# Macaron layer: half FFN, causal attention, half FFN, block-quantised FFN operands

A Trainium2 kernel in raw Bass, and a series of changes to it. Each change is traced through the code, then its result is given.

The kernel first quantises and transposes the three FFN weights into `gu_hi`, `gu_lo`, `dn_hi` and `dn_lo`, then keeps all of `x` in SBUF through a half FFN, a causal attention and a second half FFN. Each FFN runs pairs of 128-row tiles through a software pipeline in `run_steps`: LayerNorm, quantisation in blocks of 16, gate and up matmuls, SiLU, a second quantisation and the down matmul. Attention runs groups of four heads through `run_groups`, with `LT` and `RT` holding bf16 parts of the normalised rows and `prob` the exponentials. Every engine has its own stream, and order between engines, as well as between dependent instructions of one engine, comes from counting semaphores whose awaited values are mostly computed from the pair or group index. Scratch buffers are carved from one `arena`, and PSUM banks are shared between stages.

## The inputs

The reference program's inputs, by name, type and shape:

~~~text
L0_attn_x: float32 [16, 512, 256]
L0_ffn_w_gate: float32 [704, 256]
L0_ffn_w_up: float32 [704, 256]
L0_ffn_w_down: float32 [256, 704]
~~~

## The kernel

This version passes the check below.

~~~python
from contextlib import ExitStack
import numpy as np
import concourse.bass as bass
from concourse import mybir
F32 = mybir.dt.float32
F32R = mybir.dt.float32r
BF16 = mybir.dt.bfloat16
ALU = mybir.AluOpType
ACT = mybir.ActivationFunctionType
AX_X = mybir.AxisListType.X
ds = bass.ds
P = 128
BLK = 16
MAGIC = float(2.0 ** 22)
NUDGE = 1.0 + 2.0 ** -21
TINY = 1e-12
EPS = 1e-5
def macaron_kernel(nc, x_dram, wg_dram, wu_dram, wd_dram, out_dram):
    B, S, D = x_dram.shape
    I = wg_dram.shape[0]
    NT = B * S // P
    NPAIR = NT // 2
    KD = D // P
    NI = -(-I // P)
    IR = I - (NI - 1) * P
    HALF = I // 2
    XB, HB = D // BLK, I // BLK
    assert KD == 2 and NI == 6 and IR == 64 and HALF <= 512
    HD = 16
    H = D // HD
    TPS = S // P
    GH = 4
    NG = H // GH
    NGRP = B * NG
    assert TPS == 4 and NG == 4
    LPART = [0, 0, 0, 1, 1, 1, 2, 2]
    RPART = [0, 1, 2, 0, 1, 2, 0, 1]
    LROW = {0: 0, 1: 3, 2: 6}
    ctx = ExitStack()
    with ctx:
        def sb(name, shape, dt=F32):
            return ctx.enter_context(nc.sbuf_tensor(name, shape, dt))
        def sem(name):
            return ctx.enter_context(nc.semaphore(name))
        duo = [ctx.enter_context(nc.psum_tensor(f"duo{i}", [P, 2, 512], F32)) for i in range(3)]
        bank = [duo[2][:, 0, :], duo[2][:, 1, :]]
        bank += [ctx.enter_context(nc.psum_tensor(f"bank{i}", [P, 512], F32))[:, :] for i in (6, 7)]
        x = sb("x", [P, NT, D])
        gu_hi = sb("gu_hi", [P, KD, 2 * I], F32R)
        gu_lo = sb("gu_lo", [P, KD, 2 * I], F32R)
        dn_hi = sb("dn_hi", [P, NI, D], F32R)
        dn_lo = sb("dn_lo", [P, NI, D], F32R)
        xT_hi = sb("xT_hi", [P, 2, KD, P], F32R)
        xT_lo = sb("xT_lo", [P, 2, KD, P], F32R)
        hT_hi = sb("hT_hi", [P, 2, NI, P], F32R)
        hT_lo = sb("hT_lo", [P, 2, NI - 1, P], F32R)
        ident = sb("ident", [P, P])
        ident_bf = sb("ident_bf", [P, P], BF16)
        causal = sb("causal", [P, P])
        neg_half = sb("neg_half", [P, 4])
        stats = sb("stats", [P, 4, 6])
        mv = sb("mv", [P, 4, 2])
        veps = sb("veps", [P, 4])
        rstd = sb("rstd", [P, 4])
        newton = sb("newton", [P, 4])
        ARENA = 20992
        arena = sb("arena", [P, ARENA])
        class Carve:
            def __init__(self, at=0):
                self.at = at
            def __call__(self, shape, dt=F32):
                n = int(np.prod(shape))
                words = n if dt == F32 else (n + 1) // 2
                v = arena[:, self.at:self.at + words]
                self.at += words
                assert self.at <= ARENA, self.at
                if dt != F32:
                    v = v.bitcast(dt)
                names = "abcd"[:len(shape)]
                if len(shape) > 1:
                    v = v.rearrange(f"p ({' '.join(names)}) -> p {' '.join(names)}",
                                    **{k: s for k, s in zip(names[1:], shape[1:])})
                return v
        cv = Carve()
        xh = cv([2, D])
        x_max, x_rs, x_ns = cv([2 * XB]), cv([2 * XB]), cv([2 * XB])
        x_den = cv([2 * XB])
        x_n, x_y, x_q = cv([2 * D]), cv([2 * D]), cv([2 * D])
        x_mag, x_code = cv([2 * D], BF16), cv([2 * D], BF16)
        silu = cv([2, HALF])
        h_at = cv.at
        h = cv([2, 2, I])
        h_max, h_den, h_rs, h_ns = (cv([2, HB]) for _ in range(4))
        h_n, h_y = cv([2, I]), cv([2, I])
        hq_at = cv.at
        h_q = cv([2, 2, I])
        h_mag, h_code = cv([2, I], BF16), cv([2, I], BF16)
        GUW = NI * D
        DW = KD * I
        WCOLS = [GUW, GUW, DW]
        WOFF = [0, GUW, 2 * GUW]
        w_src = cv([2 * GUW + DW])
        w_max, w_den, w_rs, w_ns = (cv([GUW // BLK]) for _ in range(4))
        w_n = Carve(hq_at)([GUW])
        cv = Carve(h_at)
        w_mag, w_code = cv([GUW], BF16), cv([GUW], BF16)
        cv = Carve()
        vext = cv([2, TPS, H, 32])
        ltok = cv([2, TPS, GH, P], BF16)
        a_res = cv([TPS, GH, HD])
        LT = cv([NG, GH, S], BF16)
        RT = cv([NG, GH, S], BF16)
        prob = [cv([GH, S - kt * P]) for kt in range(TPS)]
        oT = cv([S])
        rsum = cv([TPS, GH])
        ctxo = cv([2, TPS, GH, HD])
        const_ready = sem("const_ready")
        passed = sem("passed")
        w_loaded = sem("w_loaded")
        wsem = {k: sem("w_" + k) for k in ("cleared", "max", "den", "rs", "ns", "n", "mag", "y", "code",
                                            "quant", "turned", "hi", "lo")}
        x_loaded = [sem("x_loaded0"), sem("x_loaded1")]
        stored = [sem("stored0"), sem("stored1")]
        NAMES = ("ln_bn", "ln_stats", "ln_var", "ln_pow", "ln_nt", "ln_rstd", "ln_done",
                 "x_max", "x_den", "x_rs", "x_ns", "x_norm", "x_mag", "x_y", "x_code", "x_quant",
                 "x_turned", "xT_hi", "xT_lo", "gu", "silu", "h_mul",
                 "h_max", "h_den", "h_rs", "h_ns", "h_norm", "h_mag", "h_y", "h_code", "h_quant",
                 "h_turned", "hT_hi", "hT_lo", "y", "x_added")
        ffn_sem = [{k: sem(f"f{f}_{k}") for k in NAMES} for f in range(2)]
        ANAMES = ("ln_bn", "ln_stats", "ln_var", "ln_pow", "ln_nt", "ln_rstd", "ln_done",
                  "ones", "part_a", "res_a", "part_b", "part_c", "l_turned", "l_copied",
                  "scores", "probs", "mask_p", "mask_v", "pv", "o_copied", "o_turned", "rsum", "ctx", "x_added")
        at = {k: sem("a_" + k) for k in ANAMES}
        r_loaded = [sem("r_loaded0"), sem("r_loaded1")]
        self_p = sem("self_p")
        def at_least(eng, s, v):
            if not (isinstance(v, int) and v <= 0):
                eng.wait_ge(s, v)
        def apart(eng):
            eng.sem_inc(passed, 1)
        def blocks(v):
            return v.rearrange("p (n b) -> p n b", b=BLK)
        def per_block(v, n):
            return v.rearrange("p (n b) -> p n b", b=1).broadcast_to([P, n, BLK])
        class Step:
            def __init__(self, j, u, first=None):
                self.j, self.u, self.s = j, u, 2 * j + u
                self.least = self.s if first is None else first
            def has(self, lag, n):
                return not isinstance(self.s, int) or 0 <= self.s - lag < n
            def half(self, k):
                return self.j + (self.u + k) // 2
        LAG = 3
        def run_steps(eng, step):
            for s in range(-1, 4):
                step(Step(s // 2, s % 2))
            with eng.Fori(2, NPAIR // 2 - 1) as j:
                for u in range(2):
                    step(Step(j, u))
            for s in range(NPAIR - 2, NPAIR + LAG):
                step(Step(s // 2, s % 2))
        def ffn_sync(sp, f):
            if f == 0:
                xs = x_dram.rearrange("b s d -> (b s) d").rearrange("(t p) d -> p t d", p=P)
                with sp.Fori(0, NPAIR // 2) as j:
                    for u in range(2):
                        sp.wait_ge(x_loaded[u], 16 * j)
                        apart(sp)
                        sp.dma_start(x[:, ds(4 * j + 2 * u, 2), :],
                                     xs[:, ds(4 * j + 2 * u, 2), :]).then_inc(x_loaded[u], 16)
            else:
                os_ = out_dram.rearrange("b s d -> (b s) d").rearrange("(t p) d -> p t d", p=P)
                with sp.Fori(0, NPAIR // 2) as j:
                    for u in range(2):
                        sp.wait_ge(ffn_sem[1]["x_added"], 2 * j + u + 1)
                        apart(sp)
                        sp.wait_ge(stored[u], 16 * j)
                        apart(sp)
                        sp.dma_start(os_[:, ds(4 * j + 2 * u, 2), :],
                                     x[:, ds(4 * j + 2 * u, 2), :]).then_inc(stored[u], 16)
                for u in range(2):
                    sp.wait_ge(stored[u], 16 * (NPAIR // 2))
        def ffn_tensor(pe, f):
            q = ffn_sem[f]
            pT, h4, h2, pY = bank[0], bank[1], bank[2], bank[3]
            def turn_h(g, t, par):
                T = 2 * g + t
                pe.wait_ge(q["h_quant"], T + 1)
                at_least(pe, q["hT_lo"], 2 * T - 1)
                for k in range(4):
                    mm = pe.transpose(h4[:, k * P:(k + 1) * P], h_q[:, par, t, k * P:(k + 1) * P], ident[:, :])
                mm.then_inc(q["h_turned"], 1)
                at_least(pe, q["hT_lo"], 2 * T)
                pe.transpose(h2[:, 0:P], h_q[:, par, t, 4 * P:5 * P], ident[:, :])
                pe.transpose(h2[0:IR, P:2 * P], h_q[:, par, t, 5 * P:I], ident[:, :]).then_inc(q["h_turned"], 1)
            def gate_up(d, u):
                t, c = divmod(u, 2)
                if u == 0:
                    pe.wait_ge(q["xT_lo"], d + 1)
                at_least(pe, q["h_mul"], 4 * d + u - 1)
                gate, up = duo[u % 2][:, 0, 0:HALF], duo[u % 2][:, 1, 0:HALF]
                gc, uc = c * HALF, I + c * HALF
                for k in range(KD):
                    for o, col in ((gate, gc), (up, uc)):
                        pe.matmul(o, xT_hi[:, t, k, :], gu_hi[:, k, col:col + HALF], start=(k == 0), stop=False)
                        pe.matmul(o, xT_hi[:, t, k, :], gu_lo[:, k, col:col + HALF], start=False, stop=False)
                    for o, col in ((gate, gc), (up, uc)):
                        mm = pe.matmul(o, xT_lo[:, t, k, :], gu_hi[:, k, col:col + HALF], start=False,
                                       stop=(k == KD - 1))
                mm.then_inc(q["gu"], 1)
            def turn_x(a):
                pe.wait_ge(q["x_quant"], a + 1)
                at_least(pe, q["xT_lo"], a)
                for i in range(4):
                    mm = pe.transpose(pT[:, i * P:(i + 1) * P], x_q[:, i * P:(i + 1) * P], ident[:, :])
                mm.then_inc(q["x_turned"], 1)
            def down(g):
                at_least(pe, q["x_added"], g)
                for t in range(2):
                    pe.wait_ge(q["hT_lo"], 4 * g + 2 * t + 2)
                    o = pY[:, t * D:(t + 1) * D]
                    for k in range(NI):
                        pe.matmul(o, hT_hi[:, t, k, :], dn_hi[:, k, :], start=(k == 0), stop=False)
                        mm = pe.matmul(o, hT_hi[:, t, k, :], dn_lo[:, k, :], start=False, stop=(k == NI - 1))
                        if k < NI - 1:
                            pe.matmul(o, hT_lo[:, t, k, :], dn_hi[:, k, :], start=False, stop=False)
                mm.then_inc(q["y"], 1)
            def step(st):
                s, par = st.s, (st.u + 1) % 2
                g = st.has(3, NPAIR)
                d = st.has(1, NPAIR)
                if g:
                    turn_h(s - 3, 0, par)
                if d:
                    gate_up(s - 1, 0)
                    gate_up(s - 1, 1)
                if g:
                    turn_h(s - 3, 1, par)
                if d:
                    gate_up(s - 1, 2)
                    gate_up(s - 1, 3)
                if st.has(0, NPAIR):
                    turn_x(s)
                if g:
                    down(s - 3)
            run_steps(pe, step)
        def ffn_scalar(act, f):
            q = ffn_sem[f]
            pT, h4, h2 = bank[0], bank[1], bank[2]
            def h_mag_(e, t):
                act.wait_ge(q["h_norm"], 2 * e + t + 1)
                at_least(act, q["h_code"], 2 * e + t - 1)
                act.activation(h_mag[:, t, :], h_n[:, t, :], ACT.Abs, scale=MAGIC).then_inc(q["h_mag"], 1)
            def h_hi(g, t):
                T = 2 * g + t
                act.wait_ge(q["h_turned"], 2 * T + 1)
                act.activation(hT_hi[:, t, 0:4, :], h4[:, :].rearrange("p (k n) -> p k n", k=4),
                               ACT.Copy).then_inc(q["hT_hi"], 1)
                act.wait_ge(q["h_turned"], 2 * T + 2)
                act.activation(hT_hi[:, t, 4, :], h2[:, 0:P], ACT.Copy)
                act.activation(hT_hi[0:IR, t, 5, :], h2[0:IR, P:2 * P], ACT.Copy).then_inc(q["hT_hi"], 1)
            def gate(d, u):
                act.wait_ge(q["gu"], 4 * d + u + 1)
                act.activation(silu[:, u % 2, :], duo[u % 2][:, 0, 0:HALF], ACT.Silu).then_inc(q["silu"], 1)
            def x_hi(a):
                act.wait_ge(q["x_turned"], a + 1)
                act.activation(xT_hi[:, :, :, :], pT[:, :].rearrange("p (t k n) -> p t k n", t=2, k=KD),
                               ACT.Copy).then_inc(q["xT_hi"], 1)
            def x_mag_(n):
                act.wait_ge(q["x_norm"], n + 1)
                at_least(act, q["x_code"], n)
                act.activation(x_mag, x_n, ACT.Abs, scale=MAGIC).then_inc(q["x_mag"], 1)
            def step(st):
                s = st.s
                e, g, d = st.has(2, NPAIR), st.has(3, NPAIR), st.has(1, NPAIR)
                if e:
                    h_mag_(s - 2, 0)
                if g:
                    h_hi(s - 3, 0)
                if e:
                    h_mag_(s - 2, 1)
                if d:
                    gate(s - 1, 0)
                    gate(s - 1, 1)
                if g:
                    h_hi(s - 3, 1)
                if d:
                    gate(s - 1, 2)
                    gate(s - 1, 3)
                if st.has(-1, NPAIR):
                    x_mag_(s + 1)
                if st.has(0, NPAIR):
                    x_hi(s)
            run_steps(act, step)
        def rstd_steps(pool, q, n, base):
            pool.wait_ge(q["ln_stats"], base + 1)
            apart(pool)
            v, r, t = veps[:, 0:n], rstd[:, 0:n], newton[:, 0:n]
            pool.tensor_scalar(v, mv[:, 0:n, 1], EPS, None, ALU.add).then_inc(q["ln_var"], 1)
            pool.wait_ge(q["ln_var"], base + 1)
            pool.tensor_tensor(r, v, neg_half[:, 0:n], ALU.pow).then_inc(q["ln_pow"], 1)
            pool.wait_ge(q["ln_pow"], base + 1)
            pool.tensor_tensor(t, r, r, ALU.mult).then_inc(q["ln_nt"], 1)
            pool.wait_ge(q["ln_nt"], 3 * base + 1)
            pool.tensor_tensor(t, t, v, ALU.mult).then_inc(q["ln_nt"], 1)
            pool.wait_ge(q["ln_nt"], 3 * base + 2)
            apart(pool)
            pool.tensor_scalar(t, t, -0.5, 1.5, ALU.mult, ALU.add).then_inc(q["ln_nt"], 1)
            pool.wait_ge(q["ln_nt"], 3 * base + 3)
            pool.tensor_tensor(r, r, t, ALU.mult).then_inc(q["ln_rstd"], 1)
        def ffn_pool(pool, f):
            q = ffn_sem[f]
            def x_quant(a):
                pool.wait_ge(q["x_code"], a + 1)
                at_least(pool, q["x_turned"], a)
                pool.tensor_tensor(blocks(x_q), blocks(x_code), per_block(x_ns, 2 * XB),
                                   ALU.mult).then_inc(q["x_quant"], 1)
            def h_quant(e, t, par):
                pool.wait_ge(q["h_code"], 2 * e + t + 1)
                at_least(pool, q["h_turned"], 4 * (e - 2) + 2 * t + 2)
                pool.tensor_tensor(blocks(h_q[:, par, t, :]), blocks(h_code[:, t, :]),
                                   per_block(h_ns[:, t, :], HB), ALU.mult).then_inc(q["h_quant"], 1)
            def x_norm(n):
                pool.wait_ge(q["x_rs"], n + 1)
                at_least(pool, q["x_quant"], n)
                apart(pool)
                pool.tensor_scalar(x_ns, x_max, -1.0 / 6.0, -TINY, ALU.mult, ALU.min).then_inc(q["x_ns"], 1)
                pool.tensor_tensor(blocks(x_n), xh.rearrange("p t (n b) -> p (t n) b", b=BLK),
                                   per_block(x_rs, 2 * XB), ALU.mult).then_inc(q["x_norm"], 1)
            def h_norm(d, t, par):
                pool.wait_ge(q["h_rs"], 2 * d + t + 1)
                at_least(pool, q["h_quant"], 2 * d + t - 1)
                apart(pool)
                pool.tensor_scalar(h_ns[:, t, :], h_max[:, t, :], -1.0 / 6.0, -TINY, ALU.mult,
                                   ALU.min).then_inc(q["h_ns"], 1)
                pool.tensor_tensor(blocks(h_n[:, t, :]), blocks(h[:, par, t, :]),
                                   per_block(h_rs[:, t, :], HB), ALU.mult).then_inc(q["h_norm"], 1)
            def step(st):
                s = st.s
                e, d, n = st.has(2, NPAIR), st.has(1, NPAIR), st.has(-1, NPAIR)
                if st.has(0, NPAIR):
                    pool.wait_ge(q["x_ns"], s + 1)
                    x_quant(s)
                if n:
                    rstd_steps(pool, q, 2, s + 1)
                if e:
                    pool.wait_ge(q["h_ns"], 2 * (s - 2) + 2)
                    h_quant(s - 2, 0, st.u)
                    h_quant(s - 2, 1, st.u)
                if d:
                    h_norm(s - 1, 0, (st.u + 1) % 2)
                if n:
                    x_norm(s + 1)
                if d:
                    h_norm(s - 1, 1, (st.u + 1) % 2)
            run_steps(pool, step)
        def ffn_vector(dve, f):
            q = ffn_sem[f]
            pT, h4, h2, pY = bank[0], bank[1], bank[2], bank[3]
            def ln_stats(n, st):
                if f == 0:
                    dve.wait_ge(x_loaded[(st.u + 1) % 2], 16 * (st.half(1) + 1))
                for t in range(2):
                    bn = dve.bn_stats(stats[:, t, :], x[:, ds(2 * n + t, 1), :].rearrange("p t d -> p (t d)"))
                bn.then_inc(q["ln_bn"], 1)
                dve.wait_ge(q["ln_bn"], n + 1)
                apart(dve)
                dve.bn_aggr(mv[:, 0, :], stats[:, 0, :])
                dve.bn_aggr(mv[:, 1, :], stats[:, 1, :]).then_inc(q["ln_stats"], 1)
            def ln_apply(n):
                dve.wait_ge(q["ln_rstd"], n + 1)
                at_least(dve, q["x_norm"], n)
                for t in range(2):
                    op = dve.tensor_scalar(xh[:, t, :], x[:, ds(2 * n + t, 1), :].rearrange("p t d -> p (t d)"),
                                           mv[:, t, 0:1], rstd[:, t:t + 1], ALU.subtract, ALU.mult)
                op.then_inc(q["ln_done"], 1)
            def factors(src, mx, den, rs, key, i):
                dve.tensor_reduce(mx, src, AX_X, ALU.max, apply_absolute_value=True).then_inc(q[key + "_max"], 1)
                dve.wait_ge(q[key + "_max"], i + 1)
                dve.tensor_scalar(den, mx, NUDGE / 6.0, NUDGE * TINY, ALU.mult, ALU.max).then_inc(q[key + "_den"], 1)
                dve.wait_ge(q[key + "_den"], i + 1)
                dve.reciprocal(rs, den).then_inc(q[key + "_rs"], 1)
            def x_factors(n):
                dve.wait_ge(q["ln_done"], n + 1)
                factors(xh.rearrange("p t (n b) -> p (t n) b", b=BLK), x_max, x_den, x_rs, "x", n)
            def h_factors(d, t, par):
                dve.wait_ge(q["h_mul"], 4 * d + 2 * t + 2)
                at_least(dve, q["h_norm"], 2 * d + t - 1)
                factors(blocks(h[:, par, t, :]), h_max[:, t, :], h_den[:, t, :], h_rs[:, t, :], "h", 2 * d + t)
            def grid(mag, xn, y, code, key, i, done):
                dve.wait_ge(q[key + "_mag"], i + 1)
                dve.scalar_tensor_tensor(out=y, in0=mag, scalar=1.5 * MAGIC, in1=xn, op0=ALU.max,
                                         op1=ALU.add).then_inc(q[key + "_y"], 1)
                dve.wait_ge(q[key + "_y"], i + 1)
                at_least(dve, q[key + "_quant"], done)
                dve.scalar_tensor_tensor(out=code, in0=mag, scalar=1.5 * MAGIC, in1=y, op0=ALU.max,
                                         op1=ALU.subtract).then_inc(q[key + "_code"], 1)
            def h_lo(g, t):
                T = 2 * g + t
                dve.wait_ge(q["hT_hi"], 2 * T + 1)
                dve.tensor_tensor(hT_lo[:, t, 0:4, :], h4[:, :].rearrange("p (k n) -> p k n", k=4),
                                  hT_hi[:, t, 0:4, :].bitcast(F32), ALU.subtract).then_inc(q["hT_lo"], 1)
                dve.wait_ge(q["hT_hi"], 2 * T + 2)
                dve.tensor_tensor(hT_lo[:, t, 4, :], h2[:, 0:P], hT_hi[:, t, 4, :].bitcast(F32), ALU.subtract)
                dve.tensor_tensor(hT_hi[IR:P, t, 5, :], h2[0:IR, P:2 * P], hT_hi[0:IR, t, 5, :].bitcast(F32),
                                  ALU.subtract).then_inc(q["hT_lo"], 1)
            def h_mul(d, u, par):
                t, c = divmod(u, 2)
                at_least(dve, q["h_norm"], 2 * (d - 2) + t + 1)
                dve.wait_ge(q["silu"], 4 * d + u + 1)
                dve.tensor_tensor(h[:, par, t, c * HALF:(c + 1) * HALF], silu[:, u % 2, :],
                                  duo[u % 2][:, 1, 0:HALF], ALU.mult).then_inc(q["h_mul"], 1)
            def x_lo(a):
                dve.wait_ge(q["xT_hi"], a + 1)
                dve.tensor_tensor(xT_lo[:, :, :, :], pT[:, :].rearrange("p (t k n) -> p t k n", t=2, k=KD),
                                  xT_hi[:, :, :, :].bitcast(F32), ALU.subtract).then_inc(q["xT_lo"], 1)
            def add_y(g):
                dve.wait_ge(q["y"], g + 1)
                xp = x[:, ds(2 * g, 2), :]
                dve.scalar_tensor_tensor(out=xp, in0=pY[:, :].rearrange("p (t d) -> p t d", t=2), scalar=0.5,
                                         in1=xp, op0=ALU.mult, op1=ALU.add).then_inc(q["x_added"], 1)
            def step(st):
                s = st.s
                par = (st.u + 1) % 2
                e, d, g = st.has(2, NPAIR), st.has(1, NPAIR), st.has(3, NPAIR)
                if st.has(-1, NPAIR):
                    ln_stats(s + 1, st)
                if st.has(0, NPAIR):
                    grid(x_mag, x_n, x_y, x_code, "x", s, s)
                if st.has(4, NPAIR):
                    add_y(s - 4)
                if e:
                    grid(h_mag[:, 0, :], h_n[:, 0, :], h_y[:, 0, :], h_code[:, 0, :], "h", 2 * s - 4, 2 * s - 5)
                if g:
                    h_lo(s - 3, 0)
                if d:
                    h_mul(s - 1, 0, par)
                if e:
                    grid(h_mag[:, 1, :], h_n[:, 1, :], h_y[:, 1, :], h_code[:, 1, :], "h", 2 * s - 3, 2 * s - 4)
                if d:
                    h_mul(s - 1, 1, par)
                    h_factors(s - 1, 0, par)
                if g:
                    h_lo(s - 3, 1)
                if st.has(-1, NPAIR):
                    ln_apply(s + 1)
                    x_factors(s + 1)
                if d:
                    h_mul(s - 1, 2, par)
                    h_mul(s - 1, 3, par)
                    h_factors(s - 1, 1, par)
                if st.has(0, NPAIR):
                    x_lo(s)
            run_steps(dve, step)
            add_y(NPAIR - 1)
        class Grp:
            def __init__(self, j, c):
                self.j, self.c, self.G = j, c, 8 * j + c
            def has(self, k):
                return not isinstance(self.G, int) or 0 <= self.G + k < NGRP
            def seq(self, k):
                m = (self.c + k) // 4
                return 2 * self.j + m, m % 2
        def run_groups(eng, step):
            for c in (-3, -2, -1):
                step(Grp(0, c))
            for c in range(8):
                step(Grp(0, c))
            with eng.Fori(1, NGRP // 8 - 1) as j:
                for c in range(8):
                    step(Grp(j, c))
            for c in range(8):
                step(Grp(NGRP // 8 - 1, c))
            step(Grp(NGRP // 8, 0))
        def attn_sync(sp):
            def step(st):
                k = st.G + 2
                if st.has(2):
                    g, slot = (st.c + 2) % 4, (st.c + 2) % 2
                    sp.wait_ge(at["l_copied"], 2 * k + 2)
                    apart(sp)
                    at_least(sp, at["scores"], 8 * (k - 3))
                    apart(sp)
                    at_least(sp, r_loaded[slot], 128 * st_half(st))
                    apart(sp)
                    for r, part in enumerate(RPART):
                        sp.dma_start(RT[HD * r:HD * r + HD, g, :, :],
                                     LT[HD * LROW[part]:HD * LROW[part] + HD, g, :, :]).then_inc(r_loaded[slot], 16)
            def st_half(st):
                return 4 * st.j + (st.c + 2) // 2
            run_groups(sp, step)
        def attn_tensor(pe):
            pO, pT = bank[2], bank[3]
            def turn_l(st, v):
                k = st.G + 2
                g, slot = (st.c + 2) % 4, (st.c + 2) % 2
                if v == 0:
                    pe.wait_ge(at["part_c"], k + 1)
                at_least(pe, at["l_copied"], 2 * k + v)
                at_least(pe, at["ctx"], st.G - 1 if v == 0 else st.G)
                o = pT[:, :].bitcast(BF16).rearrange("p (h n) -> p h n", h=2)
                for hh in range(2):
                    for t in range(TPS):
                        mm = pe.transpose(o[:, hh, t * P:(t + 1) * P], ltok[:, slot, t, 2 * v + hh, :], ident_bf[:, :])
                mm.then_inc(at["l_turned"], 1)
            def score(st, kt, hp):
                n = 8 * st.G + 2 * kt + hp
                g = st.c % 4
                if kt == 0 and hp == 0:
                    pe.wait_ge(r_loaded[st.c % 2], 128 * (4 * st.j + st.c // 2 + 1))
                pos = 2 * kt + hp
                at_least(pe, at["probs"], n - {0: 1, 1: 1, 2: 4}.get(pos, 2))
                w = S - kt * P
                for hh in range(2):
                    hd = 2 * hp + hh
                    mm = pe.matmul(duo[pos % 3][:, hh, 0:w], LT[:, g, hd, kt * P:(kt + 1) * P],
                                   RT[:, g, hd, kt * P:S], start=True, stop=True)
                mm.then_inc(at["scores"], 1)
            def pv(st, kt, k):
                G = st.G + k
                _, par = st.seq(k)
                g = (st.c + k) % 4
                un = 4 * G + kt
                pe.wait_ge(at["mask_v"], un + 1)
                pe.wait_ge(at["mask_p"], un + 1)
                if kt == 0:
                    at_least(pe, at["o_copied"], G)
                for j in range(GH):
                    mm = pe.matmul(pO[32 * j:32 * j + 32, kt * P:S], vext[:, par, kt, GH * g + j, :],
                                   prob[kt][:, j, :], start=(kt == 0), stop=(kt == TPS - 1))
                mm.then_inc(at["pv"], 1)
            def turn_o(st):
                pe.wait_ge(at["o_copied"], st.G)
                at_least(pe, at["l_copied"], 2 * st.G + 5 if st.has(2) else 2 * NGRP)
                at_least(pe, at["ctx"], st.G - 1)
                for t in range(TPS):
                    mm = pe.transpose(pT[:, t * P:(t + 1) * P], oT[:, t * P:(t + 1) * P], ident[:, :])
                mm.then_inc(at["o_turned"], 1)
            def step(st):
                cur, prev, nxt = st.has(0), st.has(-1), st.has(2)
                if cur:
                    score(st, 0, 0)
                    score(st, 0, 1)
                if prev:
                    pv(st, 3, -1)
                if nxt:
                    turn_l(st, 0)
                if cur:
                    score(st, 1, 0)
                    score(st, 1, 1)
                    pv(st, 0, 0)
                if prev:
                    turn_o(st)
                if cur:
                    score(st, 2, 0)
                    score(st, 2, 1)
                    pv(st, 1, 0)
                if nxt:
                    turn_l(st, 1)
                if cur:
                    score(st, 3, 0)
                    score(st, 3, 1)
                    pv(st, 2, 0)
            run_groups(pe, step)
        def attn_scalar(act):
            def step(st):
                if not st.has(0):
                    return
                for kt in range(TPS):
                    un = 4 * st.G + kt
                    at_least(act, at["pv"], un - 3)
                    for hp in range(2):
                        w = S - kt * P
                        act.wait_ge(at["scores"], 2 * un + hp + 1)
                        act.activation(prob[kt][:, 2 * hp:2 * hp + 2, :], duo[(2 * kt + hp) % 3][:, :, 0:w], ACT.Exp,
                                       scale=float(HD) ** -0.5).then_inc(at["probs"], 1)
            run_groups(act, step)
        def attn_pool(pool):
            def part_a(st):
                k = st.G + 3
                _, par = st.seq(3)
                g, slot = (st.c + 3) % 4, (st.c + 3) % 2
                bseq = st.seq(3)[0]
                pool.wait_ge(at["ln_done"], bseq + 1)
                at_least(pool, at["l_turned"], 2 * (k - 1))
                apart(pool)
                src = vext[:, par, :, GH * g:GH * g + GH, 0:HD]
                for r in range(3):
                    op = pool.tensor_copy(ltok[:, slot, :, :, HD * r:HD * r + HD], src)
                op.then_inc(at["part_a"], 1)
            def part_b(st):
                slot = (st.c + 3) % 2
                pool.wait_ge(at["res_a"], st.G + 4)
                apart(pool)
                for r in range(3, 6):
                    op = pool.tensor_copy(ltok[:, slot, :, :, HD * r:HD * r + HD], a_res)
                op.then_inc(at["part_b"], 1)
            def mask(st, kt):
                un = 4 * st.G + kt
                pool.wait_ge(at["probs"], 2 * un + 1)
                apart(pool)
                pd = prob[kt][:, 0:2, 0:P]
                pool.affine_select(out=pd, in_=pd, compare_op=ALU.is_ge, fill=0.0, base=0,
                                   pattern=[[0, 2], [1, P]], channel_multiplier=-1).then_inc(at["mask_p"], 1)
            def add(st):
                bseq = st.seq(-1)[0]
                g, slot = (st.c - 1) % 4, (st.c - 1) % 2
                pool.wait_ge(at["ctx"], st.G)
                xs = x[:, ds(TPS * bseq, TPS), GH * HD * g:GH * HD * (g + 1)]
                pool.tensor_tensor(xs, xs, ctxo[:, slot, :, :, :].rearrange("p t h d -> p t (h d)"),
                                   ALU.add).then_inc(at["x_added"], 1)
            def step(st):
                cur = st.has(0)
                if st.c % 4 == 0 and st.has(4):
                    rstd_steps(pool, at, 4, st.seq(4)[0])
                if not isinstance(st.G, int) or st.G > -3:
                    pass
                elif st.G == -3:
                    rstd_steps(pool, at, 4, 0)
                if cur:
                    mask(st, 0)
                if st.has(3):
                    part_a(st)
                if cur:
                    mask(st, 1)
                if st.has(3):
                    part_b(st)
                if cur:
                    mask(st, 2)
                if st.has(-1):
                    add(st)
                if cur:
                    mask(st, 3)
            run_groups(pool, step)
        def attn_vector(dve):
            pO, pT = bank[2], bank[3]
            def ln(bseq, par, pvd):
                for t in range(TPS):
                    bn = dve.bn_stats(stats[:, t, :],
                                      x[:, ds(TPS * bseq + t, 1), :].rearrange("p t d -> p (t d)"))
                bn.then_inc(at["ln_bn"], 1)
                dve.wait_ge(at["ln_bn"], bseq + 1)
                apart(dve)
                for t in range(TPS):
                    ag = dve.bn_aggr(mv[:, t, :], stats[:, t, :])
                ag.then_inc(at["ln_stats"], 1)
            def ln_apply(bseq, par, pvd):
                dve.wait_ge(at["ln_rstd"], bseq + 1)
                at_least(dve, at["pv"], pvd)
                for t in range(TPS):
                    op = dve.tensor_scalar(vext[:, par, t, :, 0:HD],
                                           x[:, ds(TPS * bseq + t, 1), :].rearrange("p t (h d) -> p (t h) d", d=HD),
                                           mv[:, t, 0:1], rstd[:, t:t + 1], ALU.subtract, ALU.mult)
                op.then_inc(at["ln_done"], 1)
            def res_a(st):
                par = st.seq(3)[1]
                g, slot = (st.c + 3) % 4, (st.c + 3) % 2
                dve.wait_ge(at["part_a"], st.G + 4)
                at_least(dve, at["part_b"], st.G + 3)
                dve.tensor_tensor(a_res, vext[:, par, :, GH * g:GH * g + GH, 0:HD], ltok[:, slot, :, :, 0:HD],
                                  ALU.subtract).then_inc(at["res_a"], 1)
            def part_c(st):
                slot = (st.c + 3) % 2
                dve.wait_ge(at["part_b"], st.G + 4)
                for r in (6, 7):
                    op = dve.tensor_tensor(ltok[:, slot, :, :, HD * r:HD * r + HD], a_res,
                                           ltok[:, slot, :, :, 3 * HD:4 * HD], ALU.subtract)
                op.then_inc(at["part_c"], 1)
            def l_copy(st, v):
                g = (st.c + 2) % 4
                k = st.G + 2
                dve.wait_ge(at["l_turned"], 2 * k + v + 1)
                at_least(dve, at["scores"], 8 * (k - 3))
                dve.tensor_copy(LT[:, g, 2 * v:2 * v + 2, :],
                                pT[:, :].bitcast(BF16).rearrange("p (h n) -> p h n", h=2)).then_inc(at["l_copied"], 1)
            def mask(st, kt):
                un = 4 * st.G + kt
                dve.wait_ge(at["probs"], 2 * un + 2)
                pd = prob[kt][:, 2:4, 0:P]
                dve.tensor_tensor(pd, pd, causal[:, :].rearrange("p (a n) -> p a n", a=1).broadcast_to([P, 2, P]),
                                  ALU.mult).then_inc(at["mask_v"], 1)
            def o_copy(st):
                dve.wait_ge(at["pv"], 4 * st.G)
                at_least(dve, at["o_turned"], st.G - 1)
                dve.tensor_copy(oT, pO[:, :]).then_inc(at["o_copied"], 1)
            def context(st):
                slot = (st.c - 1) % 2
                dve.wait_ge(at["o_turned"], st.G)
                at_least(dve, at["x_added"], st.G - 2)
                o = pT[:, :].rearrange("p (t h d) -> p t h d", t=TPS, h=GH)
                dve.reciprocal(rsum, o[:, :, :, HD]).then_inc(at["rsum"], 1)
                dve.wait_ge(at["rsum"], st.G)
                dve.tensor_tensor(ctxo[:, slot, :, :, :], o[:, :, :, 0:HD],
                                  rsum.unsqueeze(3).broadcast_to([P, TPS, GH, HD]), ALU.mult).then_inc(at["ctx"], 1)
            def step(st):
                cur, prev, nxt = st.has(0), st.has(-1), st.has(2)
                ln_now = (st.c % 4 == 0 and st.has(4)) or (isinstance(st.G, int) and st.G == -3)
                if ln_now:
                    if isinstance(st.G, int) and st.G == -3:
                        bq, par, pvd = 0, 0, 0
                    else:
                        bq, par = st.seq(4)
                        pvd = 4 * st.G
                    ln(bq, par, pvd)
                if cur:
                    mask(st, 0)
                if prev:
                    o_copy(st)
                if ln_now:
                    ln_apply(bq, par, pvd)
                if nxt:
                    l_copy(st, 0)
                if cur:
                    mask(st, 1)
                if st.has(3):
                    res_a(st)
                if prev:
                    context(st)
                if cur:
                    mask(st, 2)
                if nxt:
                    l_copy(st, 1)
                if st.has(3):
                    part_c(st)
                if cur:
                    mask(st, 3)
            run_groups(dve, step)
        def wrows(v, n):
            return v.rearrange("p (t k) -> p t k", t=n)
        w_gu = [wrows(w_src[:, WOFF[i]:WOFF[i] + GUW], NI) for i in range(2)]
        w_dn = wrows(w_src[:, WOFF[2]:WOFF[2] + DW], KD)
        TURNS = []
        for i in range(2):
            for k in range(KD):
                TURNS.append((i, k, 0, 4))
                TURNS.append((i, k, 4, 6))
        NTURN_GU = len(TURNS)
        for k in range(NI):
            TURNS.append((2, k, 0, KD))
        def w_sync(sp):
            for i, w in enumerate((wg_dram, wu_dram)):
                sp.dma_start(w_gu[i][:, 0:NI - 1, :],
                             w[0:(NI - 1) * P, :].rearrange("(t p) k -> p t k", p=P)).then_inc(w_loaded, 16)
                sp.dma_start(w_gu[i][0:IR, NI - 1, :], w[(NI - 1) * P:I, :]).then_inc(w_loaded, 16)
            sp.dma_start(w_dn, wd_dram.rearrange("(t p) k -> p t k", p=P)).then_inc(w_loaded, 16)
        def w_parts(i):
            n = WCOLS[i]
            return (w_src[:, WOFF[i]:WOFF[i] + n], w_n[:, 0:n], w_mag[:, 0:n], w_code[:, 0:n], n // BLK)
        def w_vector(dve):
            q = wsem
            for i in range(2):
                dve.memset(w_gu[i][IR:P, NI - 1, :], 0.0).then_inc(q["cleared"], 1)
            dve.memset(dn_lo[IR:P, NI - 1, :].bitcast(F32), 0.0).then_inc(q["cleared"], 1)
            dve.wait_ge(q["cleared"], 3)
            dve.wait_ge(w_loaded, 16 * 5)
            for i in range(3):
                src, n_, mag, code, nb = w_parts(i)
                at_least(dve, q["ns"], i)
                dve.tensor_reduce(w_max[:, 0:nb], blocks(src), AX_X, ALU.max,
                                  apply_absolute_value=True).then_inc(q["max"], 1)
                dve.wait_ge(q["max"], i + 1)
                dve.tensor_scalar(w_den[:, 0:nb], w_max[:, 0:nb], NUDGE / 6.0, NUDGE * TINY, ALU.mult,
                                  ALU.max).then_inc(q["den"], 1)
                dve.wait_ge(q["den"], i + 1)
                dve.reciprocal(w_rs[:, 0:nb], w_den[:, 0:nb]).then_inc(q["rs"], 1)
                dve.wait_ge(q["mag"], i + 1)
                dve.scalar_tensor_tensor(out=src, in0=mag, scalar=1.5 * MAGIC, in1=n_, op0=ALU.max,
                                         op1=ALU.add).then_inc(q["y"], 1)
                dve.wait_ge(q["y"], i + 1)
                at_least(dve, q["quant"], i)
                dve.scalar_tensor_tensor(out=code, in0=mag, scalar=1.5 * MAGIC, in1=src, op0=ALU.max,
                                         op1=ALU.subtract).then_inc(q["code"], 1)
            for m, (i, k, t0, t1) in enumerate(TURNS):
                dve.wait_ge(q["hi"], m + 1)
                b = w_bank(m)
                if i < 2:
                    n = min((t1 - t0) * P, I - t0 * P)
                    c = i * I + t0 * P
                    dve.tensor_tensor(gu_lo[:, k, c:c + n], b[:, 0:n], gu_hi[:, k, c:c + n].bitcast(F32),
                                      ALU.subtract).then_inc(q["lo"], 1)
                else:
                    r = P if k < NI - 1 else IR
                    dve.tensor_tensor(dn_lo[0:r, k, :], b[0:r, 0:D], dn_hi[0:r, k, :].bitcast(F32),
                                      ALU.subtract).then_inc(q["lo"], 1)
        def w_bank(m):
            return (bank + [duo[0][:, 0, :], duo[0][:, 1, :]])[m % 4]
        def w_pool(pool):
            q = wsem
            for i in range(3):
                src, n_, mag, code, nb = w_parts(i)
                pool.wait_ge(q["rs"], i + 1)
                at_least(pool, q["code"], i)
                pool.tensor_tensor(blocks(n_), blocks(src), per_block(w_rs[:, 0:nb], nb), ALU.mult)\
                    .then_inc(q["n"], 1)
                at_least(pool, q["quant"], i)
                pool.tensor_scalar(w_ns[:, 0:nb], w_max[:, 0:nb], -1.0 / 6.0, -TINY, ALU.mult,
                                   ALU.min).then_inc(q["ns"], 1)
                pool.wait_ge(q["ns"], i + 1)
                pool.wait_ge(q["code"], i + 1)
                pool.tensor_tensor(blocks(src), blocks(code), per_block(w_ns[:, 0:nb], nb), ALU.mult)\
                    .then_inc(q["quant"], 1)
        def w_scalar(act):
            q = wsem
            for i in range(3):
                _, n_, mag, _, _ = w_parts(i)
                act.wait_ge(q["n"], i + 1)
                at_least(act, q["code"], i)
                act.activation(mag, n_, ACT.Abs, scale=MAGIC).then_inc(q["mag"], 1)
            for m, (i, k, t0, t1) in enumerate(TURNS):
                act.wait_ge(q["turned"], m + 1)
                b = w_bank(m)
                if i < 2:
                    n = min((t1 - t0) * P, I - t0 * P)
                    c = i * I + t0 * P
                    act.activation(gu_hi[:, k, c:c + n], b[:, 0:n], ACT.Copy).then_inc(q["hi"], 1)
                elif k < NI - 1:
                    act.activation(dn_hi[:, k, :], b[:, 0:D], ACT.Copy).then_inc(q["hi"], 1)
                else:
                    act.activation(dn_hi[IR:P, k, :], b[0:IR, 0:D], ACT.Copy)
                    act.activation(dn_hi[0:IR, k, :], b[0:IR, 0:D], ACT.Copy).then_inc(q["hi"], 1)
        def w_tensor(pe):
            q = wsem
            pe.wait_ge(const_ready, 7)
            for m, (i, k, t0, t1) in enumerate(TURNS):
                pe.wait_ge(q["quant"], i + 1)
                at_least(pe, q["lo"], m - 3)
                b = w_bank(m)
                for t in range(t0, t1):
                    if i < 2:
                        r = P if t < NI - 1 else IR
                        mm = pe.transpose(b[:, (t - t0) * P:(t - t0) * P + r],
                                          w_gu[i][0:r, t, k * P:(k + 1) * P], ident[0:r, 0:r])
                    else:
                        r = P if k < NI - 1 else IR
                        mm = pe.transpose(b[0:r, t * P:(t + 1) * P], w_dn[:, t, k * P:k * P + r], ident[:, :])
                mm.then_inc(q["turned"], 1)
        block = ctx.enter_context(nc.Block())
        @block.sync
        def _(sp):
            w_sync(sp)
            ffn_sync(sp, 0)
            attn_sync(sp)
            ffn_sync(sp, 1)
        @block.gpsimd
        def _(pool):
            pool.memset(ident[:, :], 0.0).then_inc(const_ready, 1)
            pool.memset(ident_bf[:, :], 0.0).then_inc(const_ready, 1)
            pool.memset(causal[:, :], 1.0).then_inc(const_ready, 1)
            pool.memset(neg_half[:, :], -0.5).then_inc(const_ready, 1)
            pool.wait_ge(const_ready, 4)
            for m in (ident, ident_bf):
                pool.affine_select(out=m[:, :], in_=m[:, :], compare_op=ALU.not_equal, fill=1.0, base=0,
                                   pattern=[[-1, P]], channel_multiplier=1).then_inc(const_ready, 1)
            pool.affine_select(out=causal[:, :], in_=causal[:, :], compare_op=ALU.is_ge, fill=0.0, base=0,
                               pattern=[[1, P]], channel_multiplier=-1).then_inc(const_ready, 1)
            w_pool(pool)
            ffn_pool(pool, 0)
            pool.wait_ge(ffn_sem[0]["x_added"], NPAIR)
            pool.memset(vext[:, :, :, :, HD + 1:32].rearrange("p a t h d -> p (a t h) d"), 0.0)
            pool.memset(vext[:, :, :, :, HD].rearrange("p a t h -> p (a t h)"), 1.0).then_inc(at["ones"], 1)
            attn_pool(pool)
            ffn_pool(pool, 1)
        @block.scalar
        def _(act):
            w_scalar(act)
            ffn_scalar(act, 0)
            act.wait_ge(ffn_sem[0]["x_added"], NPAIR)
            attn_scalar(act)
            act.wait_ge(at["x_added"], NGRP)
            ffn_scalar(act, 1)
        @block.tensor
        def _(pe):
            w_tensor(pe)
            ffn_tensor(pe, 0)
            pe.wait_ge(ffn_sem[0]["x_added"], NPAIR)
            pe.wait_ge(at["ones"], 1)
            attn_tensor(pe)
            pe.wait_ge(at["x_added"], NGRP)
            ffn_tensor(pe, 1)
        @block.vector
        def _(dve):
            w_vector(dve)
            ffn_vector(dve, 0)
            dve.wait_ge(ffn_sem[0]["x_added"], NPAIR)
            attn_vector(dve)
            dve.wait_ge(at["x_added"], NGRP)
            ffn_vector(dve, 1)
_INS = ["L0_attn_x", "L0_ffn_w_gate", "L0_ffn_w_up", "L0_ffn_w_down"]
def kernel(**inputs):
    import numpy as _np
    import concourse.bacc as _bacc
    from concourse import mybir as _mybir
    from concourse.bass_utils import run_bass_kernel_spmd as _run
    nc = _bacc.Bacc("TRN2", target_bir_lowering=False, num_devices=1)
    arrays, args = {}, []
    for name in _INS:
        a = _np.ascontiguousarray(inputs[name])
        arrays[f"in_{name}"] = a
        args.append(nc.dram_tensor(f"in_{name}", a.shape, _mybir.dt.from_np(a.dtype), kind="ExternalInput").ap())
    out = nc.dram_tensor("out", arrays["in_L0_attn_x"].shape, _mybir.dt.float32, kind="ExternalOutput").ap()
    macaron_kernel(nc, *args, out)
    r = _run(nc, [arrays], core_ids=[0])
    return r.results[0]["out"]
~~~

## The check

Each version is built for the chip and then run in the instruction-level simulator with its race detector on. The run must end, and the outputs must be finite and agree with the reference within bounds. A version can fail by a data race (a PSUM bank conflict among them), a semaphore race, a deadlock, NaN or inf, wrong values, a read of memory that it has not written, or a refusal by the build. The simulator fills memory that was never written with NaN and refuses most reads of bytes that still belong to an earlier tile.

## Change 1, to the kernel above

~~~diff
--- before.py
+++ after.py
@@ -115,7 +115,6 @@
         rsum = cv([TPS, GH])
         ctxo = cv([2, TPS, GH, HD])
         const_ready = sem("const_ready")
-        passed = sem("passed")
         w_loaded = sem("w_loaded")
         wsem = {k: sem("w_" + k) for k in ("cleared", "max", "den", "rs", "ns", "n", "mag", "y", "code",
                                             "quant", "turned", "hi", "lo")}
@@ -136,8 +135,6 @@
         def at_least(eng, s, v):
             if not (isinstance(v, int) and v <= 0):
                 eng.wait_ge(s, v)
-        def apart(eng):
-            eng.sem_inc(passed, 1)
         def blocks(v):
             return v.rearrange("p (n b) -> p n b", b=BLK)
         def per_block(v, n):
@@ -165,7 +162,6 @@
                 with sp.Fori(0, NPAIR // 2) as j:
                     for u in range(2):
                         sp.wait_ge(x_loaded[u], 16 * j)
-                        apart(sp)
                         sp.dma_start(x[:, ds(4 * j + 2 * u, 2), :],
                                      xs[:, ds(4 * j + 2 * u, 2), :]).then_inc(x_loaded[u], 16)
             else:
@@ -173,9 +169,7 @@
                 with sp.Fori(0, NPAIR // 2) as j:
                     for u in range(2):
                         sp.wait_ge(ffn_sem[1]["x_added"], 2 * j + u + 1)
-                        apart(sp)
                         sp.wait_ge(stored[u], 16 * j)
-                        apart(sp)
                         sp.dma_start(os_[:, ds(4 * j + 2 * u, 2), :],
                                      x[:, ds(4 * j + 2 * u, 2), :]).then_inc(stored[u], 16)
                 for u in range(2):
@@ -294,7 +288,6 @@
             run_steps(act, step)
         def rstd_steps(pool, q, n, base):
             pool.wait_ge(q["ln_stats"], base + 1)
-            apart(pool)
             v, r, t = veps[:, 0:n], rstd[:, 0:n], newton[:, 0:n]
             pool.tensor_scalar(v, mv[:, 0:n, 1], EPS, None, ALU.add).then_inc(q["ln_var"], 1)
             pool.wait_ge(q["ln_var"], base + 1)
@@ -304,7 +297,6 @@
             pool.wait_ge(q["ln_nt"], 3 * base + 1)
             pool.tensor_tensor(t, t, v, ALU.mult).then_inc(q["ln_nt"], 1)
             pool.wait_ge(q["ln_nt"], 3 * base + 2)
-            apart(pool)
             pool.tensor_scalar(t, t, -0.5, 1.5, ALU.mult, ALU.add).then_inc(q["ln_nt"], 1)
             pool.wait_ge(q["ln_nt"], 3 * base + 3)
             pool.tensor_tensor(r, r, t, ALU.mult).then_inc(q["ln_rstd"], 1)
@@ -322,15 +314,12 @@
                                    per_block(h_ns[:, t, :], HB), ALU.mult).then_inc(q["h_quant"], 1)
             def x_norm(n):
                 pool.wait_ge(q["x_rs"], n + 1)
-                at_least(pool, q["x_quant"], n)
-                apart(pool)
                 pool.tensor_scalar(x_ns, x_max, -1.0 / 6.0, -TINY, ALU.mult, ALU.min).then_inc(q["x_ns"], 1)
                 pool.tensor_tensor(blocks(x_n), xh.rearrange("p t (n b) -> p (t n) b", b=BLK),
                                    per_block(x_rs, 2 * XB), ALU.mult).then_inc(q["x_norm"], 1)
             def h_norm(d, t, par):
                 pool.wait_ge(q["h_rs"], 2 * d + t + 1)
                 at_least(pool, q["h_quant"], 2 * d + t - 1)
-                apart(pool)
                 pool.tensor_scalar(h_ns[:, t, :], h_max[:, t, :], -1.0 / 6.0, -TINY, ALU.mult,
                                    ALU.min).then_inc(q["h_ns"], 1)
                 pool.tensor_tensor(blocks(h_n[:, t, :]), blocks(h[:, par, t, :]),
@@ -364,7 +353,6 @@
                     bn = dve.bn_stats(stats[:, t, :], x[:, ds(2 * n + t, 1), :].rearrange("p t d -> p (t d)"))
                 bn.then_inc(q["ln_bn"], 1)
                 dve.wait_ge(q["ln_bn"], n + 1)
-                apart(dve)
                 dve.bn_aggr(mv[:, 0, :], stats[:, 0, :])
                 dve.bn_aggr(mv[:, 1, :], stats[:, 1, :]).then_inc(q["ln_stats"], 1)
             def ln_apply(n):
@@ -478,11 +466,8 @@
                 if st.has(2):
                     g, slot = (st.c + 2) % 4, (st.c + 2) % 2
                     sp.wait_ge(at["l_copied"], 2 * k + 2)
-                    apart(sp)
                     at_least(sp, at["scores"], 8 * (k - 3))
-                    apart(sp)
                     at_least(sp, r_loaded[slot], 128 * st_half(st))
-                    apart(sp)
                     for r, part in enumerate(RPART):
                         sp.dma_start(RT[HD * r:HD * r + HD, g, :, :],
                                      LT[HD * LROW[part]:HD * LROW[part] + HD, g, :, :]).then_inc(r_loaded[slot], 16)
@@ -583,7 +568,6 @@
                 bseq = st.seq(3)[0]
                 pool.wait_ge(at["ln_done"], bseq + 1)
                 at_least(pool, at["l_turned"], 2 * (k - 1))
-                apart(pool)
                 src = vext[:, par, :, GH * g:GH * g + GH, 0:HD]
                 for r in range(3):
                     op = pool.tensor_copy(ltok[:, slot, :, :, HD * r:HD * r + HD], src)
@@ -591,14 +575,12 @@
             def part_b(st):
                 slot = (st.c + 3) % 2
                 pool.wait_ge(at["res_a"], st.G + 4)
-                apart(pool)
                 for r in range(3, 6):
                     op = pool.tensor_copy(ltok[:, slot, :, :, HD * r:HD * r + HD], a_res)
                 op.then_inc(at["part_b"], 1)
             def mask(st, kt):
                 un = 4 * st.G + kt
                 pool.wait_ge(at["probs"], 2 * un + 1)
-                apart(pool)
                 pd = prob[kt][:, 0:2, 0:P]
                 pool.affine_select(out=pd, in_=pd, compare_op=ALU.is_ge, fill=0.0, base=0,
                                    pattern=[[0, 2], [1, P]], channel_multiplier=-1).then_inc(at["mask_p"], 1)
@@ -640,7 +622,6 @@
                                       x[:, ds(TPS * bseq + t, 1), :].rearrange("p t d -> p (t d)"))
                 bn.then_inc(at["ln_bn"], 1)
                 dve.wait_ge(at["ln_bn"], bseq + 1)
-                apart(dve)
                 for t in range(TPS):
                     ag = dve.bn_aggr(mv[:, t, :], stats[:, t, :])
                 ag.then_inc(at["ln_stats"], 1)
~~~

The change deletes the semaphore `passed`, the helper `apart` and all its calls, and also drops the wait on `x_quant` in `x_norm`. Two things are to be checked: whether waits that now stand directly next to each other all hold before the instruction that follows them, and whether `x_norm` rewrites `x_ns` and `x_n` only after every reader of the previous pair's values is done.

`apart` runs `eng.sem_inc(passed, 1)` and nothing else; apart from the one in `x_norm`, every wait stays. Three waits now adjoin in `attn_sync` and two in the store loop; the two in `h_norm` and the two in `part_a` adjoined before. Each is its own entry in one engine's in-order stream, so the instruction behind them is released only once the last has passed.

In `x_norm(s + 1)` the old `x_ns` has one reader, `x_quant(s)`, at the head of the same Pool step. Between them runs `rstd_steps(pool, q, 2, s + 1)`, under the same condition `n`. It waits for `ln_nt` at `3 * base + 3`, raised by a Pool instruction queued behind `x_quant(s)`. The Trainium skill (GPSIMD Engine Reference) says each Q7 core takes its shares in turn and completion needs all eight cores, so that reader is done.

The old `x_n` is read by `x_mag_(s)` and the first `scalar_tensor_tensor` of `grid`. `x_code` reaches s + 1 only after both, and `x_quant(s)` waited for that count. At s = -1 no earlier pair exists.

Verdict: it passes the check.

Result: the version passed the check.

## Change 2, to the kernel above

~~~diff
--- before.py
+++ after.py
@@ -173,9 +173,7 @@
                 with sp.Fori(0, NPAIR // 2) as j:
                     for u in range(2):
                         sp.wait_ge(ffn_sem[1]["x_added"], 2 * j + u + 1)
-                        apart(sp)
                         sp.wait_ge(stored[u], 16 * j)
-                        apart(sp)
                         sp.dma_start(os_[:, ds(4 * j + 2 * u, 2), :],
                                      x[:, ds(4 * j + 2 * u, 2), :]).then_inc(stored[u], 16)
                 for u in range(2):
@@ -294,7 +292,6 @@
             run_steps(act, step)
         def rstd_steps(pool, q, n, base):
             pool.wait_ge(q["ln_stats"], base + 1)
-            apart(pool)
             v, r, t = veps[:, 0:n], rstd[:, 0:n], newton[:, 0:n]
             pool.tensor_scalar(v, mv[:, 0:n, 1], EPS, None, ALU.add).then_inc(q["ln_var"], 1)
             pool.wait_ge(q["ln_var"], base + 1)
~~~

The change removes the `apart` calls around the two waits of the store loop in `ffn_sync`, and the first `apart` call in `rstd_steps`. Two things are to be checked: whether each store still starts only after both `ffn_sem[1]["x_added"]` and `stored[u]` reach their values, and whether the first `tensor_scalar` in `rstd_steps` reads `mv` only after `ln_stats` arrives.

For pair g = 2j + u the store reads `x[:, ds(4 * j + 2 * u, 2), :]`, tiles 2g and 2g + 1. Their last writer is `add_y(g)`, which raises `x_added` to g + 1, the awaited `2 * j + u + 1`. `stored[u]` gains 16 per store, so `16 * j` means that all j earlier stores of that parity have landed. Both `wait_ge` lines remain. The Trainium skill (DMA: Bandwidth & Descriptors) says a DMA's semaphore wait is spent on the issuing sequencer before dispatch, so the `dma_start` is dispatched after both counts. The deleted `sem_inc` raised `passed`, which carries neither count.

In `rstd_steps` the line `pool.wait_ge(q["ln_stats"], base + 1)` now stands directly before the `tensor_scalar` that reads `mv[:, 0:n, 1]`. `ln_stats` rises once per pair or sequence, on the last `bn_aggr`: the second of two in the FFN, the fourth of four in attention. VectorE's queue is strict FIFO, so the earlier rows of `mv` are written too. The Pool instruction starts with base + 1 reached.

Verdict: it passes the check.

Result: the version passed the check.

## Change 3, to the kernel above

~~~diff
--- before.py
+++ after.py
@@ -531,7 +531,7 @@
                 mm.then_inc(at["pv"], 1)
             def turn_o(st):
                 pe.wait_ge(at["o_copied"], st.G)
-                at_least(pe, at["l_copied"], 2 * st.G + 5 if st.has(2) else 2 * NGRP)
+                at_least(pe, at["l_copied"], 2 * st.G + 6 if st.has(2) else 2 * NGRP)
                 at_least(pe, at["ctx"], st.G - 1)
                 for t in range(TPS):
                     mm = pe.transpose(pT[:, t * P:(t + 1) * P], oT[:, t * P:(t + 1) * P], ident[:, :])
@@ -541,14 +541,24 @@
                 if cur:
                     score(st, 0, 0)
                     score(st, 0, 1)
+                if nxt:
+                    turn_l(st, 0)
+                if prev:
+                    pv(st, 2, -1)
+                if cur:
+                    score(st, 1, 0)
+                    score(st, 1, 1)
                 if prev:
                     pv(st, 3, -1)
+                if cur:
+                    score(st, 2, 0)
+                    score(st, 2, 1)
                 if nxt:
-                    turn_l(st, 0)
-                if cur:
-                    score(st, 1, 0)
-                    score(st, 1, 1)
+                    turn_l(st, 1)
+                if cur:
                     pv(st, 0, 0)
+                    score(st, 3, 0)
+                    score(st, 3, 1)
                 if prev:
                     turn_o(st)
                 if cur:
~~~

The change edits the issue order in the `step` of `attn_tensor`, adding `score`, `pv` and `turn_l` calls ahead of `turn_o`, and raises the `l_copied` count for which `turn_o` waits. Two things are to be checked: whether each `score`, `pv` and `turn_l` unit is issued exactly once per group, and whether `l_copied` can reach `turn_o`'s count without `context` first needing `o_turned`.

At G = -2 only `nxt` is true, with k = 0. The step issues `turn_l(st, 0)`, then the added `turn_l(st, 1)`, then the retained `turn_l(st, 1)` below `turn_o`. `score` for kt 2 and 3 and `pv` for kt 2 are doubled in the same way. Each `turn_l` call writes eight transposes into `pT`, which is `bank[3]`, and adds 1 to `l_turned`: 1, 2, 3.

`l_copy(st, 1)` on DVE waits for 2 and then reads all of `pT`. The repeated call waits for `l_copied` at 2 * 0 + 1 = 1, already given by `l_copy(st, 0)`, so its eight writes run with nothing ordering them against that read. The Trainium skill (PSUM) says such a bank is not arbitrated between a TensorE write and a VectorE read; the two collide.

At G = 1 `turn_o` wants `l_copied` at 8. The eighth increment is `l_copy(st, 1)`, behind `context(st)` on DVE, which waits for `o_turned` at 1 from that `turn_o`: a circle. G = -2 comes three groups earlier, so the bank race is met first.

Verdict: it fails with a data race.

Result: the version failed with a data race.

~~~text
PsumBankConflict: PSUM bank conflict (core 0): DVE READ(bank7) and the earlier PE WRITE(bank7) both use PSUM bank 7, partitions 0-31, and nothing orders them: the earlier instruction is PE instruction #3196 and engine DVE is only synchronized with PE instructions through #3188. Two engines may not access one 2048-byte PSUM bank within the same 32-partition quadrant at the same time, reads included and whether or not their bytes overlap (here partitions 0-127 on PE and 0-127 on DVE): the bank is one single-ported RAM per partition and the hardware does not arbitrate. On trn2 the NEFF runs to completion and NRT reports TRAINIUM_NC_ERROR_TYPE_PSUM_COLLISION (NRT_EXEC_COMPLETED_WITH_ERR, code 1004), a colliding read can return corrupted data and a colliding Activation or DVE write is mostly dropped; measured for every pairing of a PE write, an Activation read or write and a DVE read or write in one block, clean across quadrants and across banks. Order the two with a semaphore wait, or put them on different banks. (neuron-cc's scheduler fences such pairs, in a pass concourse does not run; Tile serializes the accesses to each PSUM bank.)
[cut]
~~~

## Change 4, on top of change 1

~~~diff
--- before.py
+++ after.py
@@ -319,7 +319,6 @@
                                    per_block(x_rs, 2 * XB), ALU.mult).then_inc(q["x_norm"], 1)
             def h_norm(d, t, par):
                 pool.wait_ge(q["h_rs"], 2 * d + t + 1)
-                at_least(pool, q["h_quant"], 2 * d + t - 1)
                 pool.tensor_scalar(h_ns[:, t, :], h_max[:, t, :], -1.0 / 6.0, -TINY, ALU.mult,
                                    ALU.min).then_inc(q["h_ns"], 1)
                 pool.tensor_tensor(blocks(h_n[:, t, :]), blocks(h[:, par, t, :]),
~~~

The change removes the wait on `h_quant` from `h_norm`, leaving the wait on `h_rs` as the only one there. Two things are to be checked: whether the previous pair's `h_quant` has read `h_ns[:, t, :]` before `h_norm` rewrites it, and whether the readers of `h_n[:, t, :]` in `h_mag_` and `grid` have finished before it is overwritten.

In Pool step s, `h_quant(s - 2, 0, st.u)` and `h_quant(s - 2, 1, st.u)` read `h_ns[:, 0, :]` and `h_ns[:, 1, :]`. Next comes `h_norm(s - 1, 0, ...)`, whose `tensor_scalar` rewrites `h_ns[:, 0, :]`. This first happens at s = 2, where that instruction waits only for `h_rs` at 2 * 1 + 0 + 1 = 3. The count comes from `h_factors(1, 0, par)` on DVE, and the `grid` calls ahead of it ask `h_quant` for 2s - 5 = -1 and 2s - 4 = 0, which `at_least` skips. The latest of its own instructions whose completion Pool has awaited is the third `ln_nt` one inside `rstd_steps`, queued before both `h_quant` instructions. Nothing makes the rewrite follow completion of `h_quant(0, 0)`: a race on `h_ns`.

The old `h_n[:, t, :]` is read by `h_mag_` and the first `scalar_tensor_tensor` of `grid`. `h_code` rises after both, and `h_quant` waited for it, so this place holds.

On the chip one Q7 core serves the same 16 partitions in both instructions, in turn, so only the checker's rule is broken.

Verdict: it fails with a data race.

Result: the version failed with a data race.

~~~text
RaceCondition: Single-core race (core 0)
WRITE(arena) without proper synchronization with prior op READ(arena) which is Pool instruction #59, but this WRITE is only synchronized with Pool instructions through #57.
Prior Instruction I-606 :  PL TensorTensor wait:S[f0_h_code]>=1 out=[dt.float32@arena_set+9376:[[20992, 128], [1, 704]]] in=[dt.bfloat16@arena_set+25792:[[41984, 128], [1, 704]], dt.float32@arena_set+6472:[[20992, 128], [1, 44], [0, 16]]] op=AluOpType.mult  update:S[f0_h_quant]++1
[cut]
~~~

## Change 5, on top of change 1

~~~diff
--- before.py
+++ after.py
@@ -314,12 +314,12 @@
                                    per_block(h_ns[:, t, :], HB), ALU.mult).then_inc(q["h_quant"], 1)
             def x_norm(n):
                 pool.wait_ge(q["x_rs"], n + 1)
+                at_least(pool, q["x_quant"], n)
                 pool.tensor_scalar(x_ns, x_max, -1.0 / 6.0, -TINY, ALU.mult, ALU.min).then_inc(q["x_ns"], 1)
                 pool.tensor_tensor(blocks(x_n), xh.rearrange("p t (n b) -> p (t n) b", b=BLK),
                                    per_block(x_rs, 2 * XB), ALU.mult).then_inc(q["x_norm"], 1)
             def h_norm(d, t, par):
                 pool.wait_ge(q["h_rs"], 2 * d + t + 1)
-                at_least(pool, q["h_quant"], 2 * d + t - 1)
                 pool.tensor_scalar(h_ns[:, t, :], h_max[:, t, :], -1.0 / 6.0, -TINY, ALU.mult,
                                    ALU.min).then_inc(q["h_ns"], 1)
                 pool.tensor_tensor(blocks(h_n[:, t, :]), blocks(h[:, par, t, :]),
~~~

The change puts the wait on `x_quant` back into `x_norm` and removes the wait on `h_quant` from `h_norm`. Two things are to be checked: whether `h_ns[:, t, :]` and `h_n[:, t, :]` have no outstanding readers when `h_norm` rewrites them, and whether the `x_quant` count awaited in `x_norm` comes only from instructions issued earlier on the same queue.

`h_quant(s - 2, 0, st.u)` and `h_quant(s - 2, 1, st.u)` stand directly before `h_norm(s - 1, 0, ...)` in the Pool step, and the first of them reads the `h_ns[:, 0, :]` that `h_norm` rewrites. At s = 2 the rewrite waits for `h_rs` >= 3 alone. DVE produces that third count in `h_factors(1, 0, par)` after `grid` calls whose `h_quant` arguments are -1 and 0, both skipped by `at_least`. The latest Pool completion awaited before it is `ln_nt` in `rstd_steps`, ahead of both `h_quant` instructions in the queue. So the write to `h_ns` has no order against the completion of `h_quant(0, 0)`. For `h_n[:, t, :]`, `h_code` rises after `h_mag_` and `grid` have read it, and `h_quant` waited for that.

`x_quant(s)` opens the same Pool step and raises its count to s + 1 = n, so the restored wait closes no circle. It stands behind `h_norm(s - 1, 0, ...)` and names an instruction queued before `h_quant`, so it orders nothing here.

A Q7 core runs its share of both instructions in turn on its own partitions, so a chip keeps the data; the checker's rule is what breaks.

Verdict: it fails with a data race.

Result: the version failed with a data race.

~~~text
RaceCondition: Single-core race (core 0)
WRITE(arena) without proper synchronization with prior op READ(arena) which is Pool instruction #59, but this WRITE is only synchronized with Pool instructions through #57.
Prior Instruction I-608 :  PL TensorTensor wait:S[f0_h_code]>=1 out=[dt.float32@arena_set+9376:[[20992, 128], [1, 704]]] in=[dt.bfloat16@arena_set+25792:[[41984, 128], [1, 704]], dt.float32@arena_set+6472:[[20992, 128], [1, 44], [0, 16]]] op=AluOpType.mult  update:S[f0_h_quant]++1
[cut]
~~~

## Change 6, to the kernel above

~~~diff
--- before.py
+++ after.py
@@ -162,22 +162,31 @@
         def ffn_sync(sp, f):
             if f == 0:
                 xs = x_dram.rearrange("b s d -> (b s) d").rearrange("(t p) d -> p t d", p=P)
-                with sp.Fori(0, NPAIR // 2) as j:
+                def load(j, u):
+                    sp.dma_start(x[:, ds(4 * j + 2 * u, 2), :],
+                                 xs[:, ds(4 * j + 2 * u, 2), :]).then_inc(x_loaded[u], 16)
+                for u in range(2):
+                    load(0, u)
+                with sp.Fori(1, NPAIR // 2) as j:
                     for u in range(2):
                         sp.wait_ge(x_loaded[u], 16 * j)
                         apart(sp)
-                        sp.dma_start(x[:, ds(4 * j + 2 * u, 2), :],
-                                     xs[:, ds(4 * j + 2 * u, 2), :]).then_inc(x_loaded[u], 16)
+                        load(j, u)
             else:
                 os_ = out_dram.rearrange("b s d -> (b s) d").rearrange("(t p) d -> p t d", p=P)
-                with sp.Fori(0, NPAIR // 2) as j:
+                def store(j, u):
+                    sp.dma_start(os_[:, ds(4 * j + 2 * u, 2), :],
+                                 x[:, ds(4 * j + 2 * u, 2), :]).then_inc(stored[u], 16)
+                for u in range(2):
+                    sp.wait_ge(ffn_sem[1]["x_added"], u + 1)
+                    store(0, u)
+                with sp.Fori(1, NPAIR // 2) as j:
                     for u in range(2):
                         sp.wait_ge(ffn_sem[1]["x_added"], 2 * j + u + 1)
                         apart(sp)
                         sp.wait_ge(stored[u], 16 * j)
                         apart(sp)
-                        sp.dma_start(os_[:, ds(4 * j + 2 * u, 2), :],
-                                     x[:, ds(4 * j + 2 * u, 2), :]).then_inc(stored[u], 16)
+                        store(j, u)
                 for u in range(2):
                     sp.wait_ge(stored[u], 16 * (NPAIR // 2))
         def ffn_tensor(pe, f):
~~~

The change moves the first iteration of the load and store loops in `ffn_sync` ahead of each `Fori`, issuing those loads without a wait and those stores after `x_added` alone. Two things are to be checked: whether every pair is still moved once with `x_loaded[u]` and `stored[u]` counts matching their waits, and whether each peeled store follows the `add_y` that finishes its pair.

`load(0, u)` moves pairs 0 and 1, and the loop moves pairs 2j + u for j from 1 to NPAIR // 2 - 1, so each pair goes once. Inside the loop `x_loaded[u]` is awaited at `16 * j`: one peeled load and j - 1 looped ones give exactly 16 * j. The old wait at j = 0 was for 0, which holds at once. `ln_stats` for pair n waits for 16 * (n // 2 + 1) on its parity, the count its own load completes. The stores count alike: the loop waits for `stored[u]` at `16 * j`, and the closing wait for `16 * (NPAIR // 2)` matches one peeled store plus NPAIR // 2 - 1 looped ones.

The peeled `store(0, u)` reads `x[:, ds(2 * u, 2), :]` for pair u, after `sp.wait_ge(ffn_sem[1]["x_added"], u + 1)`. `add_y(g)` writes `x[:, ds(2 * g, 2), :]` and raises `x_added` once, in order of g, so count u + 1 is the completion of `add_y(u)`. `ffn_sem[1]` belongs to the second FFN alone, so increments from the first do not count.

Verdict: it passes the check.

Result: the version passed the check.

## Change 7, to the kernel above

~~~diff
--- before.py
+++ after.py
@@ -640,7 +640,6 @@
                                       x[:, ds(TPS * bseq + t, 1), :].rearrange("p t d -> p (t d)"))
                 bn.then_inc(at["ln_bn"], 1)
                 dve.wait_ge(at["ln_bn"], bseq + 1)
-                apart(dve)
                 for t in range(TPS):
                     ag = dve.bn_aggr(mv[:, t, :], stats[:, t, :])
                 ag.then_inc(at["ln_stats"], 1)
@@ -755,7 +754,7 @@
             dve.wait_ge(w_loaded, 16 * 5)
             for i in range(3):
                 src, n_, mag, code, nb = w_parts(i)
-                at_least(dve, q["ns"], i)
+                at_least(dve, q["n"], i)
                 dve.tensor_reduce(w_max[:, 0:nb], blocks(src), AX_X, ALU.max,
                                   apply_absolute_value=True).then_inc(q["max"], 1)
                 dve.wait_ge(q["max"], i + 1)
~~~

The change removes the `apart` call before `bn_aggr` in the attention `ln`, and makes `w_vector` wait on `n` instead of `ns` before each `tensor_reduce`. Two things are to be checked: whether the attention `bn_aggr` calls still read `stats` only after `ln_bn` arrives, and whether `w_pool` has finished reading `w_max` for one weight before `tensor_reduce` overwrites it for the next.

In the attention `ln`, four `bn_stats` calls fill `stats[:, t, :]` for t = 0 to 3, and the last raises `ln_bn` to bseq + 1. `dve.wait_ge(at["ln_bn"], bseq + 1)` still stands before the four `bn_aggr` calls, and VectorE's queue is strict FIFO. That place holds; the deleted `sem_inc` carried no such count.

For weight i, `w_pool` issues a `tensor_tensor` that raises `n`, then a `tensor_scalar` that reads `w_max[:, 0:nb]` into `w_ns` and raises `ns`. For i = 0, nb is 1536 / 16 = 96. At i = 1 the `tensor_reduce` on DVE overwrites the same 96 columns of `w_max` after `at_least(dve, q["n"], 1)`, which says that the first Pool instruction is complete and nothing about the second, queued behind it.

DVE's other waits in iteration 0 do not close the gap: `max`, `den` and `y` are its own, `mag` comes from an ACT instruction that waits for `n` at 1, and `quant` at 0 is skipped. All can pass with `ns` at 0, so Pool's read of `w_max` races the overwrite.

Verdict: it fails with a data race.

Result: the version failed with a data race.

~~~text
RaceCondition: Single-core race (core 0)
WRITE(arena) without proper synchronization with prior op READ(arena) which is Pool instruction #14, but this WRITE is only synchronized with Pool instructions through #13.
Prior Instruction I-588 :  PL TensorScalarPtr out=[dt.float32@arena_set+18368:[[20992, 128], [1, 96]]] in=[dt.float32@arena_set+18080:[[20992, 128], [1, 96]], -0.16666666666666666, -0.000000000001] op0=AluOpType.mult reverse0=False op1=AluOpType.min reverse1=False apply_transpose=False is_tensor_scalar_addr=False is_scalar_tensor_tensor=False is_tensor_tensor_scan=False negate_second_output=False  update:S[w_ns]++1
[cut]
~~~
